# A change to a kernel

A Trainium2 kernel in raw Bass. Each change is traced through the code before it is run; then its result is given, and at the end why.

## The inputs

From the reference program:

~~~python
kernel_name = 'mk_gnn_preln_d4_gnn_r32_6f862b'
~~~

The reference program's inputs, by name, type and shape:

~~~text
x: float32 [3125, 256]
src: int32 [50000]
dst: int32 [50000]
edge_type_2: int32 [50000]
edge_type_8: int32 [50000]
L0_gnn_Wp1: float32 [256, 256]
L0_gnn_bp1: float32 [256]
L0_gnn_Wm1: float32 [256, 512]
L0_gnn_bm1: float32 [256]
L0_gnn_Wm2: float32 [256, 512]
L0_gnn_bm2: float32 [256]
L0_gnn_Wm3: float32 [256, 512]
L0_gnn_bm3: float32 [256]
L0_gnn_ln2_g: float32 [256]
L0_gnn_ln2_b: float32 [256]
L0_gnn_ln3_g: float32 [256]
L0_gnn_ln3_b: float32 [256]
L1_gnn_w_in: float32 [256, 256]
L1_gnn_b_in: float32 [256]
L1_gnn_wq: float32 [3, 256, 256]
L1_gnn_wk: float32 [3, 256, 256]
L1_gnn_wv: float32 [3, 256, 256]
L1_gnn_wp: float32 [3, 256, 256]
L1_gnn_bp: float32 [3, 256]
L2_gnn_W_rel: float32 [2, 256, 256]
L2_gnn_b_rel: float32 [2, 256]
L2_gnn_W_ih: float32 [1024, 256]
L2_gnn_b_ih: float32 [1024]
L2_gnn_b_hh: float32 [1024]
L2_gnn_W1: float32 [128, 256]
L2_gnn_b1: float32 [128]
L2_gnn_W2: float32 [128, 128]
L2_gnn_b2: float32 [128]
L2_gnn_W3: float32 [256, 128]
L2_gnn_b3: float32 [256]
L3_gnn_weight: float32 [8, 256, 256]
L3_gnn_sl_w: float32 [256, 256]
L3_gnn_sl_b: float32 [256]
~~~

## The kernel

This version passes the check below. Parts that the changes do not touch are left out, as marked.

~~~python
from contextlib import ExitStack
import concourse.bass as bass
from concourse import mybir
F32 = mybir.dt.float32
BF16 = mybir.dt.bfloat16
I32 = mybir.dt.int32
ALU = mybir.AluOpType
ACT = mybir.ActivationFunctionType
AX_X = mybir.AxisListType.X
P = 128
N = 3125
E = 50000
D = 256
K2 = D // P
TILES = -(-E // P)
BLOCKS = -(-N // P)
NODES = BLOCKS * P
RING = 16
OHS = 8
STEPS = -(-(TILES + BLOCKS - 1) // 32) * 32
SLOTS = 24
TEAMS = SLOTS // 4
TURNS = -(-TILES // 4)
PICKED = list(range(37, TILES - 5, 12))
QUADS = -(-BLOCKS // 4)
SPAD = 512
CHUNKS = SPAD // P
assert TILES <= SPAD and STEPS <= SPAD
CHUNK = 16
NCHUNK = STEPS // CHUNK
AHEAD = 48
LAG = 32
# ... lines 33 to 38 stand in the diff
PART_AT = [0, 8, 15, 20, BLOCKS - 1, BLOCKS]
ROW = D + 1
EPS = 1e-5
RESET = -2e38
LOW = -1e30
SM_EPS = 1e-9
LAYERS = 3
REL2, REL8 = 2, 8
WIDES = 4
GATE_GROUPS = [[0]] + [[1 + 4 * q + k for k in range(4)] for q in range((BLOCKS - 1) // 4)]
GROUPS = [
    [("Wp1", 2, 256), ("Wm1", 4, 256), ("Wm2", 4, 256), ("Wm3", 4, 256), ("w_in", 2, 256)],
    [("wq", 2, 256), ("wk", 2, 256), ("wv", 2, 256), ("wp", 2, 256)],
    [("rel0", 2, 256), ("rel1", 2, 256)],
    [("typ", 2, REL8 * 256), ("self", 2, 256)],
    [("ih_i", 2, 256), ("ih_g", 2, 256), ("ih_o", 2, 256), ("W1", 2, 128), ("W2", 1, 128)],
    [("W3", 1, 256)],
# ... lines 56 to 58 left out
def plan():
    s = [("start",), ("embed",), ("runs", "max", 1), ("runs", "max", 2), ("runs", "max", 3)]
    for layer in range(LAYERS):
        s += [("project", layer), ("attention", layer)]
    s += [("relate",), ("runs", "rel"), ("runs", "typ")]
    return s
def made(s):
    each = {"embed": {"turned": 1, "mm": 1, "centred": 1, "bn": 1, "rows": 1},
            "project": {"turned": 1, "mm": 1, "out": 1},
            "attention": {"turned": 1, "mm": 1, "out": 1, "rows": 1},
            "relate": {"turned2": 1, "centred": 1, "bn": 1}}
    each = dict(each.get(s[0], {}))
    if s[0] == "runs":
        each = {1: {"turned": 1, "mm": 2, "out": 2, "rows": 1},
                2: {"turned": 1, "turned2": 1, "mm": 2, "out": 2, "bn": 1, "rows": 1},
                3: {"turned": 1, "turned2": 2, "mm": 2, "out": 2, "bn": 1, "centred": 1, "rows": 1},
                "rel": {"turned": 1, "turned2": 1, "bn": 1, "centred": 1},
                "typ": {"mm": 1, "out": 1, "rows": 1}}[s[2] if s[1] == "max" else s[1]]
# ... lines 77 to 83 stand in the diff
            return ctx.enter_context(nc.sbuf_tensor(name, shape, dt))
        def sem(name):
            return ctx.enter_context(nc.semaphore(name))
        X = sb("X", [P, BLOCKS, D])
        HC = sb("HC", [P, 2 * K2 * NODES])
        flatH = HC[:, 0:K2 * NODES]
        flatC = HC[:, K2 * NODES:]
        H = flatH.rearrange("p (b d) -> p b d", d=D)
        H_cols = flatH.rearrange("p (c n) -> p c n", c=K2)
        B_cols = sb("B", [P, K2, NODES])
        flatB = B_cols[:].rearrange("p c n -> p (c n)")
        B = flatB.rearrange("p (b d) -> p b d", d=D)
        AM = sb("AM", [P, BLOCKS * ROW + BLOCKS * P])
        A = AM[:, 0:BLOCKS * D].rearrange("p (b d) -> p b d", d=D)
        A2 = HC[:, 2 * K2 * NODES - BLOCKS * ROW:].rearrange("p (b r) -> p b r", r=ROW)
        G = AM[:, 0:3 * BLOCKS * D // 2].bitcast(BF16).rearrange("p (b s d) -> p b s d", s=3, d=D)
        flatX = X[:].rearrange("p b d -> p (b d)")
        W = sb("W", [P, max(sum(k * m for _, k, m in g) for g in GROUPS)])
        Wfold = sb("Wfold", [P, 2, K2, D])
        bias = sb("bias", [P, len(BIASES), K2])
        brow = sb("brow", [P, 4, D])
        bias_parts = sb("bias_parts", [P, D], BF16)
        ones_parts = sb("ones_parts", [P, P], BF16)
# ... lines 107 to 114 stand in the diff
        stage_out = work[:, TRS * D:].rearrange("p (k d) -> p k d", d=D)
        weighted_hot = ring[:].rearrange("p (k e) -> p k e", e=P)
        hots = W[:, 2048:2048 + HOTS * P // 2].bitcast(BF16).rearrange("p (k e) -> p k e", e=P)
        agg_cols = work[:, 0:3 * D].rearrange("p (k d) -> p k d", d=D)
        hotT = work[:, 0:OHS * P // 2].bitcast(BF16).rearrange("p (k e) -> p k e", e=P)
        apart = work[:, 1024:2048].rearrange("p (h k e) -> p h k e", h=2, k=4)
        junk = work[:, 512:768]
        row_in = work[0:CHUNK, 768:1792].rearrange("p (h a e) -> p h a e", h=2, a=4)
        run_max = work[0:CHUNK, 1792:1920]
        node_max = work[0:CHUNK, 1920:2048]
        exp_arg = work[0:CHUNK, 2048:2048 + P + 1]
        exp_out = work[0:CHUNK, 2180:2180 + P + 1]
        rescale = work[0:CHUNK, 2312:2312 + CHUNK]
        carry_in = work[0:CHUNK, 2330:2331]
        ident = sb("ident", [P, P])
        identb = sb("identb", [P, P], BF16)
        ones = sb("ones", [P, P])
# ... lines 132 to 138 left out
        idx_src = sb("idx_src", [P, SPAD], I32)
        dloc = sb("dloc", [P, SPAD])
        run_idx = {n: sb(f"run_{n}", [P, TILES], I32) for n in ("max", "rel", "typ")}
        node_id = sb("node_id", [P, BLOCKS])
        far_src = sb("far_src", [P, 3, P], I32)
        run_rst = sb("run_rst", [P, TILES])
        span_rst = sb("span_rst", [P, P])
        end_at = sb("end_at", [P, BLOCKS], I32)
        first_at = sb("first_at", [P, 1], I32)
# ... lines 148 to 151 left out
        blk = sb("blk", [1, SPAD], I32)
        rowhas = sb("rowhas", [1, SPAD])
        carry = sb("carry", [1, SPAD + 2])
# ... lines 155 to 158 left out
        edge_int = AM[:, 11 * SPAD:15 * SPAD].bitcast(I32).rearrange("p (a c e) -> p a c e", a=4, e=P)
        scratch = AM[:, 16 * SPAD:17 * SPAD]
        counts = AM[:, 17 * SPAD:17 * SPAD + 32]
        small = AM[:, 17 * SPAD + 32:17 * SPAD + 224].rearrange("p (j b) -> p j b", b=32)
        bound = AM[:, 17 * SPAD + 224:17 * SPAD + 224 + BLOCKS + 1]
        ge2 = AM[:, 17 * SPAD + 256:17 * SPAD + 256 + BLOCKS]
        bound_i = AM[:, 17 * SPAD + 288:17 * SPAD + 288 + 2 * (BLOCKS + 1)].bitcast(I32).rearrange("p (a b) -> p a b", a=2)
        where = AM[:, 17 * SPAD + 352:17 * SPAD + 352 + 2 * CHUNKS].rearrange("p (a c) -> p a c", a=2)
        has_col = AM[:, 17 * SPAD + 368:17 * SPAD + 368 + CHUNKS]
        first_loc = AM[:, 17 * SPAD + 376:17 * SPAD + 376 + CHUNKS]
        rows4 = ring[:].rearrange("p (c a e) -> p c a e", c=CHUNKS, a=4)
        attr = AM[:, 0:4 * SPAD].rearrange("p (a s) -> p a s", a=4)
        diag = AM[:, 4 * SPAD:6 * SPAD].rearrange("p (a s) -> p a s", a=2)
        row128 = AM[:, 6 * SPAD:7 * SPAD]
        pick = AM[:, 7 * SPAD:11 * SPAD].rearrange("p (c s) -> p c s", c=CHUNKS)
        run_dst = AM[:, 11 * SPAD:11 * SPAD + TILES].bitcast(I32)
        run_hi = AM[:, 12 * SPAD:12 * SPAD + 4 * TURNS]
        run_lo = AM[:, 13 * SPAD:13 * SPAD + 4 * TURNS]
        lo_hot = AM[:, 14 * SPAD:15 * SPAD].bitcast(BF16).rearrange("p (h k e) -> p h k e", h=2, k=4)
        hi_hot = AM[:, 15 * SPAD:15 * SPAD + 128].bitcast(BF16).rearrange("p (h k e) -> p h k e", h=2, k=4)
        nodes = AM[:, 15 * SPAD + 128:15 * SPAD + 448].rearrange("p (j b) -> p j b", b=32)
        far_row = AM[:, 16 * SPAD:16 * SPAD + P]
        node_ge = AM[:, 16 * SPAD + P:16 * SPAD + 2 * P]
        span_diag = AM[:, 16 * SPAD + 2 * P:16 * SPAD + 3 * P]
        first_rst = AM[:, 17 * SPAD:17 * SPAD + TILES]
        first_ge = AM[:, 18 * SPAD:18 * SPAD + TILES]
        first_col = AM[:, 18 * SPAD + 400:18 * SPAD + 402]
        quads = ring[:].rearrange("p (g k e) -> p g k e", g=4, k=4)
        load_int = ring[:, 0:4 * TILES].bitcast(I32).rearrange("p (a j) -> p a j", a=4)
        load_f = ring[:, 4 * TILES:5 * TILES]
# ... lines 189 to 204 left out
        gate = {g: AM[:, 2048 + 1024 * i:3072 + 1024 * i].rearrange("p (c e) -> p c e", c=K2) for i, g in enumerate(("i", "g", "o"))}
# ... lines 206 to 216 left out
        for i, g in enumerate(GROUPS):
# ... lines 218 to 224 left out
        def bias_of(name, c):
            return bias[:, BIASES.index(name), c:c + 1]
        def row_of(name):
            return bias_rows[ROWS.index(name)]
# ... lines 229 to 232 left out
        x_in = [sem(f"x_in{k}") for k in range(PARTS)]
# ... lines 234 to 254 left out
        tabled = sem("tabled")
# ... lines 256 to 280 left out
        far_in = [sem(f"far_in{k}") for k in range(3)]
# ... lines 282 to 295 left out
        landed = [sem(f"landed{k}") for k in range(AHEAD)]
# ... lines 297 to 316 left out
        attended = sem("attended")
        attend_added = sem("attend_added")
        expanded = sem("expanded")
        cleared = sem("cleared")
        stored = sem("stored")
        block = ctx.enter_context(nc.Block())
        def before(n, kinds):
            return sum(1 for s in PLAN[:n] if s[0] in kinds)
        def past(n, what):
            return sum(made(s).get(what, 0) for s in PLAN[:n])
        def tables(n):
            return sum(1 for s in PLAN[:n] if s[0] == "embed" or s[:2] == ("runs", "max") or s[0] == "attention" and s[1] < LAYERS - 1)
        def columns(s, k, upto=TILES):
            return sum(1 for j in range(k, upto, SLOTS) if j not in picked_in(s)) if k < SLOTS else 0
        def own_bank(s, b):
            return (0, 1, 3, 4)[b % 4] if s[2] > 1 else b % 2
        def picks_first(s, i):
            return sum(1 for j in picked_in(s) if 4 * (s[2] - 1) * (i - 1) + 3 > j - 12)
        def picks_before(n):
            return sum(len(picked_in(s)) for s in PLAN[:n])
# ... lines 337 to 343 stand in the diff
        def begin(eng, n):
            eng.wait_ge(stage_done, n)
        def loads(s):
            return {"embed": 1, "project": 2, "relate": 5}[s[0]] + (s[1] if s[0] == "project" else 0) if s[0] != "runs" else \
                (1 if s[1] == "max" else 8)
        def weights_in(eng, n):
            eng.wait_ge(weighted, 16 * loads(PLAN[n]))
        def bias_rows_in(eng, count):
# ... lines 352 to 357 stand in the diff
                skip_runtime_bounds_check_because="the table is cut to the last block")[1]
            return regs
        @block.gpsimd
        def _(pool):
            pool.memset(ones[:], 1.0)
            pool.memset(epsc[:], EPS)
            pool.memset(carry[:], LOW)
            pool.memset(tri[:], 1.0)
            pool.memset(ident[:], 0.0).then_inc(consts, 1)
            pool.iota(iota_row[:], pattern=[[1, P]], base=0, channel_multiplier=0,
                      allow_small_or_imprecise_dtypes=True)
            pool.iota(tail[:], pattern=[[P, CHUNKS]], base=0, channel_multiplier=1,
                      allow_small_or_imprecise_dtypes=True)
            pool.wait_ge(consts, 1)
            pool.affine_select(out=tri[:], in_=tri[:], compare_op=ALU.is_ge, fill=0.0, base=0,
                               pattern=[[1, P]], channel_multiplier=-1)
            pool.affine_select(out=ident[:], in_=ident[:], compare_op=ALU.not_equal, fill=1.0, base=0,
                               pattern=[[-1, P]], channel_multiplier=1).then_inc(consts, 1)
            pool.wait_ge(consts, 2)
            pool.memset(ones_parts[:], 1.0)
            pool.iota(node_id[:], pattern=[[P, BLOCKS]], base=0, channel_multiplier=1,
                      allow_small_or_imprecise_dtypes=True)
            pool.tensor_copy(identb[:], ident[:]).then_inc(consts, 1)
            for n, s in enumerate(PLAN):
                if s[0] == "attention":
                    layer = s[1]
                    pool.wait_ge(tabled, 16 * PARTS * tables(n))
# ... lines 385 to 390 stand in the diff
                            held(t)[:, 0:D], None, table,
                            bass.IndirectOffsetOnAxis(ap=idx_src[:, t:t + 1], axis=0)).then_inc(landed[t % AHEAD], 16)
                elif s[0] == "runs":
                    src = {"max": table, "rel": table_rel, "typ": table_typ}[s[1]]
                    m = before(n, ("runs",))
                    if s[1] == "max":
                        pool.wait_ge(tabled, 16 * PARTS * tables(n))
                        pool.wait_ge(loaded, 16 * 6)
                    elif s[1] == "rel":
                        pool.wait_ge(rel_tabled[0], 16 * REL2 * 4)
                        pool.wait_ge(rel_tabled[1], 16 * REL2 * 2)
                    else:
                        begin(pool, n)
                        for k in range(WIDES):
                            pool.wait_ge(wided[k], 16 * (len(range(k, BLOCKS, WIDES)) + (3 if k == (BLOCKS - 1) % WIDES else 0)))
                    for j in range(TILES):
                        k, g = j % SLOTS, j // 4
                        if j >= SLOTS and j % 4 == 0:
                            pool.wait_ge(written[g % TEAMS], 16 * (drained(n, g % TEAMS) + g // TEAMS))
                            pool.wait_ge(pooled, m * TILES + j - SLOTS + 5)
                        if j in picked_in(s):
                            continue
                        pool.indirect_dma_start(
                            run_slot(k), None, src,
                            bass.IndirectOffsetOnAxis(ap=run_idx[s[1]][:, j:j + 1], axis=0)).then_inc(landed[k], 16)
# ... lines 416 to 418 left out
                    pool.indirect_dma_start(
                        first_row, None, prefix[0:TILES * P], bass.IndirectOffsetOnAxis(ap=first_at[:, 0:1], axis=0)).then_inc(first_in, 16)
# ... lines 421 to 423 left out
                    for b in range(BLOCKS):
                        pool.indirect_dma_start(
                            B[:, b, :], None, prefix,
                            bass.IndirectOffsetOnAxis(ap=end_at[:, b:b + 1], axis=0)).then_inc(landed[b], 16)
        @block.sync
        def _(sp):
            def load(group, to, which=0):
                width = sum(k * m for _, k, m in GROUPS[group])
                sp.dma_start(to[:, 0:width], weights[group][which]).then_inc(weighted, 16)
            def load_row(name, k):
                sp.dma_start(brow[:, k, :], row_of(name)).then_inc(brow_in, 16)
            def write_table(n, rows):
                to = table.rearrange("(b p) d -> p b d", p=P)
                for i in range(PARTS):
                    part_of = slice(PART_AT[i], PART_AT[i + 1])
                    sp.wait_ge(rows_made, past(n, "rows") + PART_AT[i + 1])
                    sp.dma_start(to[:, part_of, :], rows[:, part_of, :]).then_inc(tabled, 16)
                    if PLAN[n] == ("runs", "max", 3):
                        sp.dma_start(stash[:, part_of, :], X[:, part_of, :]).then_inc(stashed, 16)
            for n, s in enumerate(PLAN):
                if s[0] == "start":
                    sp.dma_start(X[:, 0:TRS, :], xN[:, 0:TRS, :]).then_inc(x_in[0], 16)
# ... lines 446 to 448 left out
                    for k in range(1, PARTS):
                        sp.dma_start(X[:, TRS * k:TRS * (k + 1), :], xN[:, TRS * k:TRS * (k + 1), :]).then_inc(x_in[k], 16)
                    for a, part_in in enumerate((load_int[:, 0], load_int[:, 1], run_idx["max"][:], load_int[:, 2], load_int[:, 3])):
                        sp.dma_start(part_in, runs[a]).then_inc(loaded, 16)
                    sp.dma_start(bias[:], biases).then_inc(loaded, 16)
                    sp.wait_ge(rows_ready, 1)
                    sp.dma_start(prefix[TILES * P + P:TILES * P + P + 1], zero_row).then_inc(stored, 16)
                elif s[0] == "embed":
                    write_table(n, A)
                elif s[0] == "runs":
                    begin(sp, n)
                    m = before(n, ("runs",))
                    if m == 0:
                        sp.wait_ge(tabled, 16 * PARTS)
                        sp.wait_ge(stored, 16)
                        sp.dma_start(run_dst, runs[0]).then_inc(edges_in, 16)
# ... lines 465 to 478 left out
                    grid = prefix[0:TILES * P].rearrange("(p j) d -> p j d", j=TILES)
                    far = 0
                    for g in range(TURNS):
                        while far < len(picked_in(s)) and picked_in(s)[far] // 4 - 10 <= g:
                            if far >= 3:
                                sp.wait_ge(quad_made, QUADS * (picks_before(n) + far - 2))
                            sp.dma_start(far_src[:, far % 3, :], picks[far:far + 1, :].to_broadcast([P, P])).then_inc(far_in[far % 3], 16)
                            far += 1
                        size = min(4, TILES - 4 * g)
                        if m == 0 and g == 29:
                            sp.wait_ge(hist_done, TURNS)
                            for a in range(4):
                                sp.dma_start(edge_int[:, a], edges[a].rearrange("(c p e) -> p c e", c=CHUNKS, e=P)).then_inc(edges_in, 16)
                        rows = flatC[:, g % TEAMS * 4 * D:(g % TEAMS * 4 + size) * D].rearrange("p (j d) -> p j d", d=D)
                        sp.wait_ge(pooled, m * TILES + 4 * g + size)
                        sp.dma_start(grid[:, 4 * g:4 * g + size, :], rows).then_inc(written[g % TEAMS], 16)
                    sp.wait_ge(fix_made, m + 1)
                    sp.dma_start(prefix[TILES * P:TILES * P + P], fixed_row).then_inc(fixed, 16)
# ... lines 497 to 502 stand in the diff
                        to = table_typ.rearrange("(b p r) d -> b p (r d)", p=P, r=REL8)
                        for b in range(BLOCKS - 1):
                            sp.wait_ge(wide_out, 4 * (b + 1))
                            sp.dma_start(to[b], wide(b % WIDES)).then_inc(wided[b % WIDES], 16)
                        for k in range(4):
                            sp.wait_ge(wide_out, 4 * (BLOCKS - 1) + k + 1)
                            sp.dma_start(to[BLOCKS - 1][:, 512 * k:512 * (k + 1)],
                                         wide((BLOCKS - 1) % WIDES)[:, 512 * k:512 * (k + 1)]).then_inc(wided[(BLOCKS - 1) % WIDES], 16)
                    else:
                        for i in range(PARTS):
# ... lines 513 to 519 stand in the diff
                    if s[1] == LAYERS - 1:
                        load_row("br_0", 2)
                        load_row("br_1", 3)
                    sp.wait_ge(folded, s[1] + 1)
                    if s[1] < LAYERS - 1:
                        load(1, W[:], s[1] + 1)
                    else:
# ... lines 527 to 538 stand in the diff
                        for k in (2, 3, 4, 0, 1):
                            if k == 2:
                                sp.wait_ge(attended, LAYERS * STEPS - AHEAD // 2 - 8)
                            elif k == 0:
                                sp.wait_ge(attended, LAYERS * STEPS)
                            sp.dma_start(X[:, TRS * k:TRS * (k + 1), :], stash[:, TRS * k:TRS * (k + 1), :]).then_inc(x_in[k], 16)
                elif s[0] == "relate":
                    begin(sp, n)
                    for first, last in ((0, 5), (5, 10), (10, 15), (15, 20), (20, 24), (24, 25)):
                        sp.wait_ge(rel_made, last)
                        half, at = first // TRS % 2, first % TRS
                        for r in range(REL2):
                            to = table_rel[r * NODES:(r + 1) * NODES, :].rearrange("(b p) d -> p b d", p=P)
                            sp.dma_start(to[:, first:last, :], rel_rows[:, half, at:at + last - first, r, :]).then_inc(rel_tabled[half], 16)
        @block.scalar
        def _(act):
            def root(n, b, second=False):
# ... lines 556 to 561 left out
            for n, s in enumerate(PLAN):
# ... lines 563 to 578 left out
                elif s[0] == "runs" and s[1] == "max":
                    begin(act, n)
                    def distances(x):
                        c, g = x // QUADS, x % QUADS
                        act.wait_ge(far_in[c % 3], 16 * (far_before(n, c % 3) + c // 3 + 1))
# ... lines 584 to 586 left out
                        for b in range(4 * g, min(4 * g + 4, BLOCKS)):
                            last = nc.scalar.activation(apart[:, z % 2, b % 4, :], far_src[:, c % 3, :], ACT.Abs, bias=node_id[:, b:b + 1], scale=-1.0)
# ... lines 589 to 599 left out
                    def make_quads(first, last):
                        for x in range(QUADS * first, QUADS * last):
                            if x == QUADS * first:
# ... lines 603 to 668 left out
                elif s[0] == "attention":
                    begin(act, n)
                    layer = s[1]
                    t0, q0, c0 = layer * STEPS, layer * (STEPS // 4), layer * NCHUNK
# ... lines 673 to 682 left out
                    def weigh(u):
                        act.wait_ge(cols_in, c0 + u // CHUNK + 1)
                        if u >= RING:
                            act.wait_ge(attended, t0 + u - RING + 1)
# ... lines 687 to 698 left out
                    for t in range(WHOLE + BLOCKS + 4):
                        if t % 4 == 1 and t // 4 + 1 < STEPS // 4:
# ... lines 701 to 703 left out
                        if WEIGH <= t < STEPS + WEIGH:
# ... lines 705 to 741 left out
                elif s == ("runs", "rel"):
# ... lines 743 to 825 left out
        def _(pe):
# ... lines 827 to 837 left out
            for n, s in enumerate(PLAN):
# ... lines 839 to 858 left out
                elif s[0] == "project":
                    begin(pe, n)
                    weights_in(pe, n)
                    for f, (a, b) in enumerate((("wq", "wk"), ("wv", "wp"))):
# ... lines 863 to 881 left out
                elif s[0] == "runs":
                    begin(pe, n)
                    m = before(n, ("runs",))
# ... lines 885 to 920 left out
                    if s[1] == "max":
                        wide_w = wview[f"Wm{s[2]}"]
                        def pick_rows(c):
                            x = picks_before(n) + c
                            if c >= 2:
                                pe.wait_ge(pooled, m * TILES + PICKED[c - 2] + 1)
# ... lines 927 to 956 left out
                    pe.wait_ge(pooled, (m + 1) * TILES)
                    tail_row = run_slot((TILES - 1) % SLOTS)
# ... lines 959 to 965 left out
                    if s[1] == "max":
                        for i in range(BLOCKS + 6):
                            if i < BLOCKS:
                                pe.wait_ge(landed[i], 16 * (landings(n, i) + columns(s, i) + 1))
# ... lines 970 to 995 left out
                    elif s[1] == "rel":
                        def turn_ends(b):
                            pe.wait_ge(landed[b], 16 * (landings(n, b) + columns(s, b) + 1))
# ... lines 999 to 1079 left out
                elif s[0] == "attention":
                    begin(pe, n)
                    layer = s[1]
                    t0, q0, c0 = layer * STEPS, layer * (STEPS // 4), layer * NCHUNK
                    pe.wait_ge(cleared, layer + 1)
# ... lines 1085 to 1101 left out
                    def attend(u):
# ... lines 1103 to 1105 left out
                        nc.tensor.matmul(PS[:, 3 + u % 3, 0:ROW], weighted_hot[:, u % RING, :], held(u),
                                         start=True, stop=True).then_inc(attended, 1)
# ... lines 1108 to 1124 left out
                    def turn_sums(b):
                        pe.wait_ge(attend_added, t0 + (TILES + b if b < BLOCKS - 1 else STEPS))
                        if b == 0:
                            pe.wait_ge(scored, t0 + STEPS)
# ... lines 1129 to 1131 left out
                    def project_sums(b):
# ... lines 1133 to 1135 left out
                        else:
                            pe.wait_ge(hot_in, q0 + STEPS // 4)
# ... lines 1138 to 1140 left out
                    for t in range(WHOLE + BLOCKS + 2):
                        if t < STEPS and t % CHUNK == 0:
                            blocks = block_regs(pe, t, CHUNK)
                        if t % 4 == 0 and t // 4 + 1 < STEPS // 4:
                            turn_hots(t // 4 + 1)
                        if t < STEPS:
                            expand(t, blocks[t % CHUNK])
                        if CHUNK <= t < STEPS + CHUNK:
                            softmax_part(t // CHUNK - 1, t % CHUNK)
                        if LAG <= t < STEPS + LAG:
# ... lines 1151 to 1187 left out
        def _(dve):
# ... lines 1189 to 1213 left out
            def centre(n, b, rows, to, freed, second=False):
                if freed:
                    dve.wait_ge(turned2 if PLAN[n][0] != "embed" else turned, freed)
# ... lines 1217 to 1222 left out
            def prepare():
                dve.wait_ge(edges_in, 16)
                hi_i = first_rst.bitcast(I32)
# ... lines 1226 to 1230 left out
                link(V.tensor_copy(run_hi[:, 0:TILES], hi_i))
                link(V.tensor_copy(first_ge, run_dst))
                yield
                link(V.scalar_tensor_tensor(run_lo[:, 0:TILES], run_hi[:, 0:TILES], -float(P), first_ge, ALU.mult, ALU.add))
                yield
                for g in range(TURNS):
                    lo_at, hi_at = (v[:, 4 * g:4 * g + 4].rearrange("p (k o) -> p k o", o=1) for v in (run_lo, run_hi))
                    row = iota_row[:].rearrange("p (o e) -> p o e", o=1)
                    if g >= 2:
                        dve.wait_ge(hist_done, g - 1)
                    V.tensor_tensor(lo_hot[:, g % 2], row.to_broadcast([P, 4, P]), lo_at.to_broadcast([P, 4, P]), ALU.is_equal)
                    V.tensor_tensor(hi_hot[:, g % 2, :, 0:BLOCKS], row[:, :, 0:BLOCKS].to_broadcast([P, 4, BLOCKS]),
# ... lines 1243 to 1267 left out
                link(V.tensor_scalar(far_row, iota_row[:], float(TILES), None, ALU.mult))
# ... lines 1269 to 1273 left out
                link(V.scalar_tensor_tensor(cross, at_p, float(TILES), begun, ALU.mult, ALU.is_gt))
                link(V.scalar_tensor_tensor(upto, at_p, float(TILES * P), el, ALU.add, ALU.subtract))
# ... lines 1276 to 1280 left out
                link(V.tensor_scalar(upto, el, -1.0, float(TILES * P + P), ALU.mult, ALU.add))
# ... lines 1282 to 1292 left out
                link(V.scalar_tensor_tensor(first_col[:, 0:1], tail[:, 0:1], float(TILES), first_col[:, 1:2], ALU.mult, ALU.add))
# ... lines 1294 to 1325 left out
                first, cnt, cum, shift, step_d, ge = (small[:, j, 0:BLOCKS] for j in range(6))
                link(V.tensor_copy(first, bound_i[:, 0, 0:BLOCKS]))
# ... lines 1328 to 1330 left out
                link(V.scalar_tensor_tensor(cnt, cnt, 1.0, first, ALU.add, ALU.subtract))
# ... lines 1332 to 1340 left out
                link(V.tensor_tensor(shift, first, cum, ALU.subtract))
# ... lines 1342 to 1355 left out
                link(V.tensor_scalar(where[:, 0, :], where[:, 0, :], float(TILES - 1), None, ALU.min))
# ... lines 1357 to 1372 left out
                link(V.tensor_copy(idx_src[:], PS[:, 2, :]))
# ... lines 1374 to 1401 left out
            for n, s in enumerate(PLAN):
# ... lines 1403 to 1407 left out
                elif s[0] == "embed":
# ... lines 1409 to 1413 left out
                    for i in range(BLOCKS + 1):
                        if i < BLOCKS:
                            if i % TRS == 0:
                                dve.wait_ge(x_in[i // TRS], 16)
# ... lines 1418 to 1426 left out
                    bi, hi = BIASES.index("bi"), BIASES.index("hi")
# ... lines 1428 to 1430 left out
                    link(V.scalar_tensor_tensor(load_f, load_int[:, 2], float(NODES), run_idx["max"][:], ALU.mult, ALU.add))
# ... lines 1432 to 1434 left out
                elif s[0] == "runs":
                    begin(dve, n)
                    m = before(n, ("runs",))
# ... lines 1438 to 1446 left out
                    def inside():
                        if m == 0:
                            for _ in prepare():
# ... lines 1450 to 1477 left out
                    for j in range(TILES):
                        k = j % SLOTS
                        if j in picked_in(s):
                            dve.wait_ge(picked, picks_before(n) + PICKED.index(j) + 1)
                            fresh = PS[:, (2, 5)[PICKED.index(j) % 2], 0:D]
                        else:
                            dve.wait_ge(landed[k], 16 * (landings(n, k) + columns(s, k, j + 1)))
# ... lines 1485 to 1487 left out
                        else:
                            dve.wait_ge(pooled, m * TILES + j)
                            V.scalar_tensor_tensor(run_slot(k), run_slot((j - 1) % SLOTS), run_rst[:, j:j + 1], fresh,
                                                   fade, join).then_inc(pooled, 1)
                        if m == 0 or j % 4 == 3:
                            next(work_inside, None)
                    for _ in work_inside:
# ... lines 1495 to 1587 left out
                                    add_last(b)
                                for b in GATE_GROUPS[q + 1][:3]:
                                    give(b)
                            if q + 2 < groups:
                                cell(q + 2)
                                mix(q + 2)
                            if q + 1 < groups:
                                for b in GATE_GROUPS[q + 1][3:]:
                                    give(b)
                    else:
                        for b in range(BLOCKS):
                            dve.wait_ge(landed[b], 16 * (landings(n, b) + columns(s, b) + 1))
                            dve.wait_ge(mm_out, o0 + BLOCKS)
                            V.scalar_tensor_tensor(X[:, b, :], B[:, b, :], rdeg[:, b:b + 1], X[:, b, :], ALU.mult, ALU.add).then_inc(rows_made, 1)
                elif s[0] == "project":
                    begin(dve, n)
                    p0 = s[1] * BLOCKS
# ... lines 1605 to 1610 stand in the diff
                    def rest(b):
                        dve.wait_ge(high_made, p0 + b + 1)
                        if b >= TRS:
                            dve.wait_ge(low_made, p0 + b - TRS + 1)
                        V.tensor_tensor(stage_out[:, b % TRS, :], PS[:, b % 2, 0:D], G[:, b, 0, :], ALU.subtract).then_inc(mm_out, 1)
                    def low(b):
                        dve.wait_ge(mid_made, p0 + b + 1)
                        V.tensor_tensor(G[:, b, 2, :], stage_out[:, b % TRS, :], G[:, b, 1, :], ALU.subtract).then_inc(low_made, 1)
                    for i in range(BLOCKS + 2):
                        if i < BLOCKS:
                            rest(i)
                        if 0 <= i - 2 < BLOCKS:
                            low(i - 2)
                        if 0 <= i - 1 < BLOCKS:
                            b = i - 1
                            if b == 0:
                                dve.wait_ge(tabled, 16 * PARTS * tables(n))
                                bias_rows_in(dve, 14 if s[1] == LAYERS - 1 else 10 + s[1])
                            mark(V.tensor_tensor(B[:, b, :], B[:, b, :], brow[:, 0, :], ALU.add))
                    dve.wait_ge(vec, done[0])
                    dve.wait_ge(low_made, p0 + BLOCKS)
                    dve.sem_inc(stage_done, 1)
                elif s[0] == "attention":
                    begin(dve, n)
                    layer = s[1]
                    t0, q0, c0 = layer * STEPS, layer * (STEPS // 4), layer * NCHUNK
                    r0 = layer * (NCHUNK // 2)
                    def make_hots(q):
                        if q >= HOTS // 4:
                            dve.wait_ge(weighted_made, t0 + 4 * q - HOTS + 4)
                        at = dloc[:, 4 * q:4 * q + 4].rearrange("p (k o) -> p k o", o=1).to_broadcast([P, 4, P])
                        row = iota_row[:].rearrange("p (o e) -> p o e", o=1).to_broadcast([P, 4, P])
                        V.tensor_tensor(hots[:, 4 * q % HOTS:4 * q % HOTS + 4, :], row, at, ALU.is_equal).then_inc(hot_made, 1)
# ... lines 1644 to 1650 stand in the diff
                    def softmax_part(c, k):
                        row = row_in[:, c % 2]
                        if k == 3:
                            dve.wait_ge(score_turned, c0 + c + 1)
                            dve.wait_ge(rows_in[c % 2], 16 * (r0 + c // 2 + 1))
                            dve.wait_ge(node_done, c0 + c)
                            V.tensor_tensor_scan(run_max, row[:, 0, :], sT, LOW, ALU.add, ALU.max).then_inc(run_done, 1)
                        elif k == 5:
                            dve.wait_ge(tail_turned, c0 + c + 1)
                            dve.wait_ge(carried, c0 + c)
                            V.tensor_tensor_scan(carry[0:1, c * CHUNK + 1:(c + 1) * CHUNK + 1], rowhas[0:1, c * CHUNK:(c + 1) * CHUNK], tailT,
                                                 carry[0:1, c * CHUNK:c * CHUNK + 1], ALU.add, ALU.max).then_inc(carried, 1)
                        elif k == 7:
                            dve.wait_ge(carry_turned, c0 + c + 1)
                            dve.wait_ge(arg_ready, c0 + c)
                            V.tensor_copy(carry_in, carryT).then_inc(carry_copied, 1)
                        elif k == 8:
                            dve.wait_ge(carry_copied, c0 + c + 1)
                            V.scalar_tensor_tensor(run_max, row[:, 2, :], carry_in, run_max, ALU.add, ALU.max).then_inc(merged, 1)
                        elif k == 9:
                            dve.wait_ge(merged, c0 + c + 1)
                            V.tensor_tensor_scan(node_max[:, ::-1], row[:, 1, ::-1], run_max[:, ::-1], LOW, ALU.add, ALU.max).then_inc(node_done, 1)
# ... lines 1673 to 1688 left out
                    def take(u, block):
                        dve.wait_ge(attended, t0 + u + 1)
                        dve.wait_ge(cols_in, c0 + u // CHUNK + 1)
                        dve.wait_ge(attend_added, t0 + u)
                        to = A2[:, bass.ds(block, 1), :].rearrange("p o d -> p (o d)")
                        V.scalar_tensor_tensor(to, to, fcol[:, u // CHUNK % 2, u % CHUNK:u % CHUNK + 1], PS[:, 3 + u % 3, 0:ROW],
# ... lines 1695 to 1699 left out
                    def sum_of(b):
                        dve.wait_ge(attend_added, t0 + (TILES + b if b < BLOCKS - 1 else STEPS))
                        sums_in[b] = mark(V.tensor_scalar(rcol[:, b:b + 1], A2[:, b, D:ROW], SM_EPS, None, ALU.add))
# ... lines 1703 to 1709 left out
                    for t in range(WHOLE + BLOCKS + 3):
                        if t < STEPS:
                            score_of(t)
                        if CHUNK <= t < STEPS + CHUNK:
                            softmax_part(t // CHUNK - 1, t % CHUNK)
                        if t % 4 == 1 and (t + 7) // 4 < STEPS // 4:
# ... lines 1716 to 1718 left out
                        if LAG <= t < STEPS + LAG:
# ... lines 1720 to 1724 left out
                        if 0 <= t - WHOLE < BLOCKS:
                            sum_of(t - WHOLE)
                elif s[0] == "relate":
                    begin(dve, n)
                    ticks, ready = {}, {}
                    for i in range(BLOCKS + 5):
                        if 0 <= i - 5 < BLOCKS:
                            b = i - 5
                            dve.wait_ge(second_done, b + 1)
                            if b >= 2 * TRS and b % TRS == 0:
                                dve.wait_ge(rel_tabled[b // TRS % 2], 16 * REL2 * (b // (2 * TRS)))
                            V.tensor_tensor(rel_rows[:, b // TRS % 2, b % TRS], PS[:, 3, :].rearrange("p (r d) -> p r d", r=REL2),
                                            brow[:, 2:4, :], ALU.add).then_inc(second_out, 1)
                        if 0 <= i - 1 < BLOCKS:
                            b = i - 1
                            invert(n, b)
                            centre(n, b, X[:, b, :], rel_nodes[:, b % 3, :], u0 + b - 2 if b >= 3 else 0)
# ... lines 1742 to 1748 stand in the diff
                            aggregate(n, b, ticks[b])
def edge_rows(src, dst):
    import numpy as np
    pad = SPAD * P - E
    d = np.concatenate([np.full(1, -1, np.int32), dst, np.full(pad + 1, 9999, np.int32)])
    return np.stack([d[1:-1], d[:-2], d[2:], np.concatenate([src, np.zeros(pad, np.int32)])])
def run_rows(src, dst, type2, type8):
    import numpy as np
    pad = TILES * P - E
    d = np.concatenate([np.full(1, -1, np.int32), dst, np.full(pad, 9999, np.int32)])
    rest = [np.concatenate([a, np.zeros(pad, np.int32)]) for a in (src, type2, type8)]
    return np.stack([d[1:], d[:-1], *rest]).reshape(5, P, TILES)
def picked_rows(rows):
    import numpy as np
    return np.ascontiguousarray(rows[2][:, PICKED].T)
def kernel(**inputs):
    import numpy as np
# ... lines 1766 to 1773 left out
    xN = np.zeros((NODES, D), x.dtype)
    xN[:N] = x
    xN = np.ascontiguousarray(xN.reshape(BLOCKS, P, D).transpose(1, 0, 2))
    ih = a["L2_gnn_W_ih"]
    w = [
        group([a["L0_gnn_Wp1"].T, a["L0_gnn_Wm1"].T, a["L0_gnn_Wm2"].T, a["L0_gnn_Wm3"].T,
               a["L1_gnn_w_in"]])[None],
        np.stack([group([a["L1_gnn_wq"][i].T, a["L1_gnn_wk"][i].T, a["L1_gnn_wv"][i].T, a["L1_gnn_wp"][i]]) for i in range(LAYERS)]),
# ... lines 1782 to 1788 left out
         a["L2_gnn_b1"], a["L2_gnn_b2"]]
    bias = np.zeros((len(b), D), x.dtype)
    for i, v in enumerate(b):
        bias[i, :len(v)] = v
    bias = np.ascontiguousarray(bias.reshape(len(b), K2, P).transpose(2, 0, 1))
    rows = [a["L0_gnn_bp1"], a["L0_gnn_bm1"], a["L0_gnn_bm2"], a["L0_gnn_bm3"], a["L0_gnn_ln2_g"], a["L0_gnn_ln2_b"],
            a["L0_gnn_ln3_g"], a["L0_gnn_ln3_b"], a["L1_gnn_b_in"], *a["L1_gnn_bp"], *a["L2_gnn_b_rel"], a["L2_gnn_b3"], a["L3_gnn_sl_b"]]
    rows = np.ascontiguousarray(np.broadcast_to(np.stack(rows)[:, None, :], (len(rows), P, D)))
    nc = bacc.Bacc("TRN2", target_bir_lowering=False, num_devices=1)
    arrays = {}
    def put(name, v):
        arrays[name] = np.ascontiguousarray(v)
        return nc.dram_tensor(name, v.shape, mybir.dt.from_np(v.dtype), kind="ExternalInput").ap()
    e = put("edges", edge_rows(a["src"], a["dst"]))
    by_run = run_rows(a["src"], a["dst"], a["edge_type_2"], a["edge_type_8"])
    runs, picks = put("runs", by_run), put("picks", picked_rows(by_run))
    args = [e, runs, picks, put("xN", xN), [put(f"w{i}", v) for i, v in enumerate(w)], put("bias_in", bias), put("bias_rows", rows)]
# ... lines 1806 to 1812 stand in the diff
    got = r.results[0]["outN"]
    return np.ascontiguousarray(got.transpose(1, 0, 2).reshape(NODES, D)[:N])
~~~

## The check

Each version is built for the chip and then run in the instruction-level simulator with its race detector on. The run must end, and the outputs must be finite and agree with the reference within bounds. A version can fail by a data race, a semaphore race, a deadlock, NaN or inf, wrong values, a read of memory that it has not written, or a refusal by the build. The simulator fills memory that was never written with NaN and refuses most reads of bytes that still belong to an earlier tile. The race detector takes semaphore waits and drains, with what follows from them, as order. Queue order serves between TensorE's matmuls and transposes, except in the row-tile case below; on another engine it does not order a compute instruction's write after an earlier compute instruction's read, whatever the distance. It also counts as data races, when nothing orders them, two engines on one PSUM bank and 32-partition quadrant, reads included; two matmuls from different row tiles of one tiling mode into one bank and quadrant; and two Pool instructions in which different Q7 cores both read or both write the same 16 partitions, the cores being counted from each operand's start partition. A wait on an engine's compute instruction covers its earlier compute instructions. Most reads of SBUF or PSUM bytes last written under another tensor's name are refused, padding included.

## Change 1, to the kernel above

~~~diff
--- before.py
+++ after.py
@@ -33,6 +33,9 @@
 WHOLE = TILES + LAG + 1
 WEIGH = 29
 HOTS = 40
+LONE = [56 + 48 * i for i in range(8)]
+BITES = 3
+BITE_ROWS = -(-P // BITES)
 FLOOR = 1.9287498479639178e-22
 TRS = 5
 PARTS = BLOCKS // TRS
@@ -77,7 +80,7 @@
     return {k: v * BLOCKS for k, v in each.items()}
 def picked_in(s):
     return PICKED if s[:2] == ("runs", "max") and s[2] > 1 else []
-def gnn_kernel(nc, edges, runs, picks, xN, weights, biases, bias_rows, out, table, table_rel, table_typ, stash, step_rows, prefix):
+def gnn_kernel(nc, edges, runs, picks, xN, weights, biases, bias_rows, out, table, table_rel, table_typ, stash, step_idx, step_rows, prefix):
     PLAN = plan()
     with ExitStack() as ctx:
         def sb(name, shape, dt=F32):
@@ -107,8 +110,11 @@
         ring = sb("ring", [P, RING * P])
         rows_h = HC[:, 0:AHEAD // 2 * ROW].rearrange("p (k r) -> p k r", r=ROW)
         rows_x = flatX[:, 0:AHEAD // 2 * ROW].rearrange("p (k r) -> p k r", r=ROW)
+        spare = sb("spare", [P, 2, ROW])
         def held(t):
             k = t % AHEAD
+            if t in LONE:
+                return spare[:, LONE.index(t) % 2, :]
             return rows_h[:, k, :] if k < AHEAD // 2 else rows_x[:, k - AHEAD // 2, :]
         work = sb("work", [P, 2 * TRS * D])
         stage_in = work[:, 0:TRS * D].rearrange("p (k d) -> p k d", d=D)
@@ -337,7 +343,7 @@
         def far_before(n, k):
             return sum(len(picked_in(s)[k::3]) for s in PLAN[:n])
         def landings(n, k):
-            return (before(n, ("attention",)) * len(range(k, STEPS, AHEAD))
+            return (before(n, ("attention",)) * sum(1 for t in range(k, STEPS, AHEAD) if t not in LONE)
                     + sum(columns(s, k) + (1 if k < BLOCKS else 0) for s in PLAN[:n] if s[0] == "runs"))
         def drained(n, q):
             return before(n, ("runs",)) * len(range(q, TURNS, TEAMS))
@@ -352,6 +358,21 @@
             eng.wait_ge(brow_in, 16 * count)
         def part(b, a):
             return G[:, bass.ds(b, 1), a, :].rearrange("p o d -> p (o d)")
+        def fetch_lone(eng, n, i, bite):
+            layer = PLAN[n][1]
+            first, last = bite * BITE_ROWS, min((bite + 1) * BITE_ROWS, P)
+            if bite == 0:
+                eng.wait_ge(tabled, 16 * PARTS * tables(n))
+                eng.wait_ge(x_in[4], 16 * (1 + layer * len(LONE) + i + 1))
+                if i >= 2:
+                    eng.wait_ge(attended, layer * STEPS + LONE[i - 2] + 1)
+            regs = nc.values_load_multi_w_load_instructions(
+                far_src[0:1, i % 3, first:last], engines=(eng.engine,), min_val=0, max_val=NODES - 1,
+                skip_runtime_bounds_check_because="the indices are the graph's own")[1]
+            for p in range(first, last):
+                eng.dma_start(held(LONE[i])[p:p + 1, 0:D], table[bass.ds(regs[p - first], 1), :]).then_inc(far_in[i % 3], 16)
+        def lone_in(n, i):
+            return 16 * (far_before(n, i % 3) + P * (PLAN[n][1] * len(range(i % 3, len(LONE), 3)) + i // 3 + 1))
         def block_regs(eng, s, count=RING):
             regs = nc.values_load_multi_w_load_instructions(
                 blk[0:1, bass.ds(s, count)], engines=(eng.engine,), min_val=0, max_val=BLOCKS - 1,
@@ -385,6 +406,8 @@
                     for t in range(STEPS):
                         if layer == 0 and t == AHEAD // 2:
                             pool.wait_ge(stashed, 16 * PARTS)
+                        if t in LONE:
+                            continue
                         if t >= AHEAD:
                             pool.wait_ge(attended, layer * STEPS + t - AHEAD + 1)
                         pool.indirect_dma_start(
@@ -497,6 +520,7 @@
                     if m == 0:
                         sp.wait_ge(rows_ready, 2)
                         sp.dma_start(step_rows.rearrange("(c q) a e -> q c a e", q=P), rows4).then_inc(stored, 16)
+                        sp.dma_start(step_idx.rearrange("c p -> p c"), idx_src[:, LONE[0]::AHEAD][:, 0:len(LONE)]).then_inc(stored, 16)
                     if s[1] == "max":
                         write_table(n, B if s[2] == 3 else A)
                     elif s[1] == "rel":
@@ -513,7 +537,7 @@
                             part_of = slice(PART_AT[i], PART_AT[i + 1])
                             sp.wait_ge(rows_made, past(n, "rows") + PART_AT[i + 1])
                             sp.dma_start(out[:, part_of, :], X[:, part_of, :]).then_inc(stored, 16)
-                        sp.wait_ge(stored, 16 * (2 + PARTS))
+                        sp.wait_ge(stored, 16 * (3 + PARTS))
                 elif s[0] == "project":
                     begin(sp, n)
                     load_row(f"bp_{s[1]}", 0)
@@ -527,12 +551,19 @@
                         load(2, W[:])
                 elif s[0] == "attention":
                     begin(sp, n)
-                    sp.wait_ge(stored, 32)
+                    sp.wait_ge(stored, 48)
                     chunks = before(n, ("attention",)) * NCHUNK
+                    def list_lone(i):
+                        sp.dma_start(far_src[0:1, i % 3, :], step_idx[i:i + 1, :]).then_inc(x_in[4], 16)
+                    list_lone(0)
                     for c in range(NCHUNK):
                         if c >= 2:
                             sp.wait_ge(weights_turned, chunks + c - 1)
                         sp.dma_start(row_in[:, c % 2], step_rows[c * CHUNK:(c + 1) * CHUNK]).then_inc(rows_in[c % 2], 16)
+                        if c < BITES * len(LONE):
+                            fetch_lone(sp, n, c // BITES, c % BITES)
+                            if c % BITES == BITES - 1 and c // BITES + 1 < len(LONE):
+                                list_lone(c // BITES + 1)
                     if s[1] < LAYERS - 1:
                         write_table(n, B)
                     else:
@@ -1605,6 +1636,7 @@
                     V.memset(A2, 0.0)
                     if s[1] == 0:
                         V.memset(rows_h[:, :, D:ROW], 1.0)
+                        V.memset(spare[:, :, D:ROW], 1.0)
                         dve.wait_ge(stashed, 16 * PARTS)
                         link(V.memset(rows_x[:, :, D:ROW], 1.0))
                     dve.sem_inc(cleared, 1)
@@ -1644,7 +1676,10 @@
                     def score_of(t):
                         k = t % AHEAD
                         dve.wait_ge(expanded, t0 + t + 1)
-                        dve.wait_ge(landed[k], 16 * (landings(n, k) + t // AHEAD + 1))
+                        if t in LONE:
+                            dve.wait_ge(far_in[LONE.index(t) % 3], lone_in(n, LONE.index(t)))
+                        else:
+                            dve.wait_ge(landed[k], 16 * (landings(n, k) + t // AHEAD + 1))
                         dve.wait_ge(scored, t0 + t)
                         V.tensor_tensor_reduce(junk, PS[:, t % 3, 0:D], held(t)[:, 0:D], 1.0, 0.0, ALU.mult, ALU.add,
                                                score[:, t // CHUNK % 2, t % CHUNK:t % CHUNK + 1]).then_inc(scored, 1)
@@ -1742,7 +1777,7 @@
                         if i < BLOCKS:
                             b = i
                             if b % TRS == 0:
-                                dve.wait_ge(x_in[b // TRS], 32)
+                                dve.wait_ge(x_in[b // TRS], 32 + (16 * LAYERS * len(LONE) if b // TRS == 4 else 0))
                             ready[b] = mark(V.tensor_tensor(X[:, b, :], X[:, b, :], B[:, b, :], ALU.add))
                             dve.wait_ge(vec, ready[b])
                             ticks[b] = stats(n, b, X[:, b, :])
@@ -1806,7 +1841,7 @@
     args.append(nc.dram_tensor("outN", (P, BLOCKS, D), F32, kind="ExternalOutput").ap())
     for name, shape, dt in (("table", (NODES, D), F32), ("table_rel", (REL2 * NODES, D), F32),
                             ("table_typ", (REL8 * NODES, D), F32), ("stash", (P, BLOCKS, D), F32),
-                            ("step_rows", (SPAD, 4, P), F32), ("prefix", (TILES * P + P + 1, D), F32)):
+                            ("step_idx", (len(LONE), P), I32), ("step_rows", (SPAD, 4, P), F32), ("prefix", (TILES * P + P + 1, D), F32)):
         args.append(nc.dram_tensor(name, shape, dt, kind="Internal").ap())
     gnn_kernel(nc, *args)
     r = run_bass_kernel_spmd(nc, [arrays], core_ids=[0])
~~~

### Trace

1. The hunks in order.
- Constants `LONE`, `BITES = 3`, `BITE_ROWS`.
- A `step_idx` parameter.
- SBUF tensor `spare` [128, 2, 257], and `held(t)` sends LONE steps to it.
- `landings` leaves LONE steps out.
- New `fetch_lone` and `lone_in` (`x_in[4]`, `attended`, `far_src`, `far_in`).
- Pool skips LONE steps.
- A DMA `idx_src` → `step_idx`, +16 on `stored`, whose waits become 48 and 16*(3+PARTS).
- SP lists and fetches inside the chunk loop.
- DVE memset of the ones column of `spare`.
- `score_of` waits on `far_in` for LONE steps.
- The relate wait on `x_in[4]` grows.
- DRAM tensor `step_idx` (8, 128) I32.

2. Numbers. TILES = 391, BLOCKS = 25, STEPS = 416, NCHUNK = 26, PARTS = 5. LONE = 56, 104, 152, 200, 248, 296, 344, 392, each ≡ 8 mod 48. BITE_ROWS = 43, so bites cover rows 0–42, 43–85, 86–127. 3*8 = 24 bites fit in 26 chunks.

3. Does `landed[8]` still count? `range(8, 416, 48)` has 9 entries; removing 8 leaves t = 8. Pool increments once per layer, `score_of(8)` waits for `landings + 0 + 1`, and later runs add 1 per attention through `landings`. Other k keep 9 (k < 32) or 8. The counts agree.

4. Who writes `step_idx`? The slice `idx_src[:, 56::48][:, 0:8]` gives columns 56…392, matching LONE; [128, 8] matches "c p -> p c". It is I32 on both sides. `idx_src` is written by `link(V.tensor_copy(idx_src[:], PS[:, 2, :]))` in `prepare`. The DMA follows `sp.wait_ge(rows_ready, 2)`; the line that increments `rows_ready` is left out, though the rows it announces are sent in the DMA just before. Elementwise steps give 1024 tiny runs, far under the 65,535 descriptors per engine that the Trainium skill's DMA page allows. Legal, slow only.

5. `stored`: zero row, step rows, step indices make 48 before attention; five out parts end at 16*8, equal to 16*(3+5). The earlier wait for 16 sees only the zero row issued. Consistent.

6. `x_in[4]`. Start gives 16. Layer 0, list 0 raises it to 32; `fetch_lone` waits 16*(1+0+0+1) = 32. Layer 1, i = 3: 16*(1+8+4) = 208, with 1+8+4 increments issued. Last, layer 2, i = 7: 16*25 = 400. The stash reload makes 416; relate waits 32 + 16*24 = 416. Each list is waited for before the next is issued, so no two are open.

7. Is `far_src` overwritten while read? In the runs it feeds ACT; `begin(sp, n)` lies between. Within a layer, list 3 rewrites slot 0 after fetch 2, whose bite 0 waits `attended` ≥ 57. Attending step 56 needs its score, and that waits for `far_in[0]`, hence for DMAs built from the registers loaded from slot 0. The same chain covers i = 4 to 7. Reads of slots 1 and 2 by the earlier stage are behind `stage_done`.

8. `far_in` counts. PICKED has 30 entries, two runs, 20 per slot. Layer 0, i = 0: 16*(20+128). i = 3: 16*(20+256). i = 6: 16*(20+384). Layer 1, i = 0: 16*(20 + 128*4), as slot 0 carries three lists a layer; slot 2 carries two, and `len(range(2, 8, 3))` = 2. Could lone 3's increments meet lone 0's wait? Fetch 3 waits `attended` for LONE[1] first, after step 56 was scored. Every wait takes the full total of what is issued, as the DMA page requires.

9. Rows in `spare`. Fetch 2 writes slot 0 again after `attended` passes step 56, so PE has read it; DVE's score read precedes that matmul through the weights. Fetches 0 and 1 of a later layer follow `begin`. `table` is waited for with `tabled` at the same count Pool uses. Its next write waits for `rows_made`, after the attention sums. DMA fills columns 0:256 by single rows [1, 256] on both sides. The ones column is memset in layer 0, before a linked memset and `cleared`; the PE waits `cleared`. All 257 columns thus have a writer, under the name `spare`.

10. Can SP stall the chunk pipeline? At c = 3i it waits `attended` for 56+48(i-2), reached near t = 48i-8 with LAG 32. The next row chunk, 3i+1, is needed at softmax t = 16(3i+2)+3 = 48i+35. For i = 2: attended 57 at t = 88, chunk 7 needed at t = 131. The other way: bite 2 at c = 3i+2 waits `weights_turned` for chunk 3i. Those weights serve `weigh` from t = 48i+29, while DVE scores LONE[i] at 48i+56. For i = 0: 29 against 56; for i = 7: 365 against 392. No cycle.

11. Does PE or ACT wait on `landed[8]` for step 56? The printed `attend` reads `held(u)`; the three lines before it are left out. No printed attention line outside Pool and DVE uses `landed`.

12. Reload of X in layer 2. From `attended` ≥ 1216, the remaining steps 384–415 use k = 0–31, so rows_x indices 0–7, flatX below 2056; parts 2–4 begin at 2560. `spare` shares no bytes with X. Closed.

13. Registers: 43 indices per load on SP against 16 in `block_regs`; the Trainium skill does not say how many an engine has. Space: printed tensors sum to 25600+51200+25600+38500+18432+4096+4096+768+8192+10240+1280 = 188004, plus index, run and far tensors 12600 and single-row tensors 6152, about 206.8 kB with `bias` small. `spare` adds 2056, near 208.8 kB of about 212,800; the left-out tensors (`tri`, `iota_row` and small columns) must fit about 4 kB. `tri` and `iota_row` take 1024. The total cannot be formed, and no printed line exceeds it.

14. Weighing: the counts, slots and waits close, most of them on printed lines. The riskiest new access is the row DMA into `spare` after reuse, closed by `eng.wait_ge(attended, layer * STEPS + LONE[i - 2] + 1)`. What remains open is a build refusal over registers or space, possible but unsupported. The forecast is that the version should pass.

Verdict before the run: it passes the check (chance of passing: 77 in 100).

### Result

The version was refused by the build.

~~~text
ValueError: Your last dimension for step_idx ap.ap=[[1, 128], [128, 8]] isn't contiguous! This results in O(n) DMAs for 1 element each. Fix or silence with `dma_start(..., allow_slow_non_contiguous=True)` or `with nc.allow_non_contiguous_dma(reason=...)`, which add [1, 1] padding
  line 1846, in kernel: gnn_kernel(nc, *args)
  line 451, in gnn_kernel: @block.sync
  line 523, in _: sp.dma_start(step_idx.rearrange("c p -> p c"), idx_src[:, LONE[0]::AHEAD][:, 0:len(LONE)]).then_inc(stored, 16)
~~~

## Trying a fix

The message names the `step_idx` operand of the DMA added beside `step_rows`. `step_idx` is (8, 128), so "c p -> p c" gives [[1, 128], [128, 8]]: 128 rows of eight elements, each 128 words from the last. Without an opt-out the build refuses this last dimension, which is not contiguous; the source columns, 48 apart, are strided too. Step 4 called these 1024 one-element runs legal. A repair must supply an actual transposition before the store. In `prepare` the columns already stand in `PS[:, 2, :]`; a copy keeps eight of them, a matmul with `ident` turns them in attention layer 0, and `far_src`, idle there, takes the integer rows. The store then moves eight contiguous rows of 128. The list and row DMAs are already contiguous and stay.

~~~diff
--- before.py
+++ after.py
@@ -112,4 +112,5 @@
         rows_x = flatX[:, 0:AHEAD // 2 * ROW].rearrange("p (k r) -> p k r", r=ROW)
         spare = sb("spare", [P, 2, ROW])
+        lone = sb("lone", [P, len(LONE)])
         def held(t):
             k = t % AHEAD
@@ -521,5 +522,4 @@
                         sp.wait_ge(rows_ready, 2)
                         sp.dma_start(step_rows.rearrange("(c q) a e -> q c a e", q=P), rows4).then_inc(stored, 16)
-                        sp.dma_start(step_idx.rearrange("c p -> p c"), idx_src[:, LONE[0]::AHEAD][:, 0:len(LONE)]).then_inc(stored, 16)
                     if s[1] == "max":
                         write_table(n, B if s[2] == 3 else A)
@@ -552,4 +552,7 @@
                 elif s[0] == "attention":
                     begin(sp, n)
+                    if s[1] == 0:
+                        sp.wait_ge(picked, picks_before(n) + 2)
+                        sp.dma_start(step_idx, far_src[0:len(LONE), 2, :]).then_inc(stored, 16)
                     sp.wait_ge(stored, 48)
                     chunks = before(n, ("attention",)) * NCHUNK
@@ -1114,4 +1117,8 @@
                     t0, q0, c0 = layer * STEPS, layer * (STEPS // 4), layer * NCHUNK
                     pe.wait_ge(cleared, layer + 1)
+                    if layer == 0:
+                        nc.tensor.matmul(PS[0:len(LONE), 0, 0:P], lone[:], ident[:],
+                                         start=True, stop=True).then_inc(picked, 1)
+                        pe.wait_ge(picked, picks_before(n) + 2)
                     small_id = ident[0:CHUNK, 0:CHUNK]
                     def turn_hots(q):
@@ -1402,4 +1409,5 @@
                 link(V.tensor_tensor(dloc[:], PS[:, 0, :], row128, ALU.subtract))
                 yield
+                V.tensor_copy(lone[:], PS[:, 2, LONE[0]:LONE[-1] + 1:AHEAD])
                 link(V.tensor_copy(idx_src[:], PS[:, 2, :]))
                 yield
@@ -1668,4 +1676,7 @@
                     t0, q0, c0 = layer * STEPS, layer * (STEPS // 4), layer * NCHUNK
                     r0 = layer * (NCHUNK // 2)
+                    if layer == 0:
+                        dve.wait_ge(picked, picks_before(n) + 1)
+                        V.tensor_copy(far_src[0:len(LONE), 2, :], PS[0:len(LONE), 0, 0:P]).then_inc(picked, 1)
                     def make_hots(q):
                         if q >= HOTS // 4:
~~~

Both sides of the store now end in 128 contiguous words, and `stored` still reaches 48 before the first list. `picked` stands at 60 after the runs, has no later picks, and goes to 61 and 62; PE waits for the copy before bank 0 is rewritten, and list 2 overwrites slot 2 only after the store. New risks are 32 bytes per partition and left-out users of bank 0 or `picked`. The 43 registers per bite may hide a second refusal, which weighs most. Chance of passing: 62 in 100.

The patched version was refused by the build.

~~~text
DOES NOT COMPILE: (TensorLoad: I-12722)Source Kernel "kernel:"File "kernel.py",line 370 [INTERNAL_ERROR] [NCC_IXCG032] TensorLoad/Store needs more than 32 register slots
 6# 0x000055F854A2459B in bin/walrus_driver
[cut]
~~~

### A second try, on top of the first

The first fault is gone: the `step_idx` message no longer appears, and a fault that it hid shows now in code generation. The message, cut after the backend frames, says that a TensorLoad needs more than 32 register slots. `fetch_lone` is the only printed load of that size: `BITE_ROWS` is 43, so one call of `values_load_multi_w_load_instructions` takes 43, 43 and 42 indices in the three bites, all above 32. The other printed loads, through `block_regs`, take 16. Step 13 saw 43 against 16 but left it open. A repair must cap one load. `BITES = 4` would give 32 rows, but 32 bites do not fit 26 chunks and six would be lost; so each bite is split inside `fetch_lone` into loads of at most `RING` = 16.

~~~diff
--- before.py
+++ after.py
@@ -368,9 +368,11 @@
                 if i >= 2:
                     eng.wait_ge(attended, layer * STEPS + LONE[i - 2] + 1)
-            regs = nc.values_load_multi_w_load_instructions(
-                far_src[0:1, i % 3, first:last], engines=(eng.engine,), min_val=0, max_val=NODES - 1,
-                skip_runtime_bounds_check_because="the indices are the graph's own")[1]
-            for p in range(first, last):
-                eng.dma_start(held(LONE[i])[p:p + 1, 0:D], table[bass.ds(regs[p - first], 1), :]).then_inc(far_in[i % 3], 16)
+            for at in range(first, last, RING):
+                upto = min(at + RING, last)
+                regs = nc.values_load_multi_w_load_instructions(
+                    far_src[0:1, i % 3, at:upto], engines=(eng.engine,), min_val=0, max_val=NODES - 1,
+                    skip_runtime_bounds_check_because="the indices are the graph's own")[1]
+                for p in range(at, upto):
+                    eng.dma_start(held(LONE[i])[p:p + 1, 0:D], table[bass.ds(regs[p - at], 1), :]).then_inc(far_in[i % 3], 16)
         def lone_in(n, i):
             return 16 * (far_before(n, i % 3) + P * (PLAN[n][1] * len(range(i % 3, len(LONE), 3)) + i // 3 + 1))
~~~

Loads of 16, 16 and 11 (or 10) stay under 32, and 16 is a size already built through `block_regs`. Each bite still issues the same 43 or 42 row DMAs, so `far_in` and `lone_in` keep their totals, and the waits at bite 0 still stand first. Each group's DMAs are issued before the next load. What remains open is the first run of the turned indices in the simulator: bank 0, `picked`, and the single-row DMAs. Chance of passing: 66 in 100.

The patched version passed the check.

The run confirms that the build now accepts the store and the loads, and the simulator finds no race or wrong value; the patched version was not run on a chip. The patch cures both faults and keeps the change, at the price of a PE wait for DVE's copy in layer 0. The count of 60 on `picked` and the free bank 0 rested on left-out lines. "`far_src`, idle there" holds, on the printed lines, only until the store has landed: `list_lone(0)`, the first to write it again, comes after `sp.wait_ge(stored, 48)`. The first try's "must supply an actual transposition" is too strict: the message also offers `allow_slow_non_contiguous=True`. The second message names line 370, which by the hunk header of the second patch is the load in `fetch_lone`.

## Why change 1 failed

Two rules of the build decide the case, both taken from its messages: in raw Bass a DMA's last dimension with a step above 1 and count above 1 is refused unless the code opts out, and one register load has a ceiling on its slots. The DMA page of the Trainium skill gives the ground of the first: a strided last dimension lowers to one descriptor per element. Before the change, `step_rows` kept `e` innermost, and `block_regs` loaded few enough values.

On a chip. The build refuses this version, so no program exists and nothing reaches a chip.

The trace in hindsight. Step 4 went wrong. It reached the very line and tested the pattern against the descriptor limit alone, as if the builder accepted any pattern below it. The neighbouring DMA to `step_rows`, rearranged to "q c a e", keeps `e` innermost with step 1, a contrast that the step did not draw.

Step 13 came near the second fault: it set 43 indices beside the 16 of `block_regs`, but asked how many registers an engine has, not how many one load may fill. Step 14 then called a refusal over registers "possible but unsupported". It also left the `step_idx` store out of what remained open, so its forecast of a pass was wrong.

Step 12 holds: at `attended` ≥ 1216 steps 384–415 remain, with k = 0–31, so `rows_x` indices 0–7 and 8 × 257 = 2056 floats; step 392 alone reads `spare`, which the step sets apart from X. The counts and slots of steps 6 to 10 were run in the patched version, which passed.

To carry over. When a change adds a DMA with a rearranged or strided view, write out the [step, count] pairs of both sides; in raw Bass a last dimension on the DRAM side with a step above 1 and count above 1, as here, is refused unless the view is made contiguous, for example by turning the data first, or the code opts out; a descriptor count under the engine's limit does not lift this. When a change loads many registers at once, compare the size of one load with the loads that already build and with the 32 register slots that the message gives as the ceiling.
